# Three-layer feature-interaction network over 39 embeddings with a dense top

A Trainium2 kernel in raw Bass, and a series of changes to it. Each change is traced through the code, then its result is given.

The kernel scores 512 rows in four groups of 128, each group as four tiles of 512 columns, with one instruction stream per engine and semaphores as the only order between them. GpSimd gathers embeddings; the tensor engine transposes them into PSUM, and scalar and vector split them into high and low parts in `x0_cols`. For each tile the tensor engine replicates rows with selector matrices into three `rep` banks, vector forms products in `z`, scalar and GpSimd or vector split those into `z_hi` and `z_lo`, and the tensor engine contracts them into `acc0` and `acc1`. Sync, with scalar for one rotation of the first tile, rotates the first-layer result `x1_rot` by DMA, and the two `side` banks stage transposes, third-layer sums and the dense top. A preamble step with place -1 computes the first tile's first layer before `run_steps` starts.

## The inputs

The reference program's inputs, by name, type and shape:

~~~text
dense_ctx: float32 [512, 16]
ids: int32 [512, 39]
tbl_0: float32 [1250, 16]
tbl_1: float32 [12500, 16]
tbl_2: float32 [1250, 16]
tbl_3: float32 [1000, 16]
tbl_4: float32 [125000, 16]
tbl_5: float32 [1000, 16]
tbl_6: float32 [12500, 16]
tbl_7: float32 [12500, 16]
tbl_8: float32 [1000, 16]
tbl_9: float32 [1250, 16]
tbl_10: float32 [12500, 16]
tbl_11: float32 [1250, 16]
tbl_12: float32 [1000, 16]
tbl_13: float32 [1250, 16]
tbl_14: float32 [1000, 16]
tbl_15: float32 [1000, 16]
tbl_16: float32 [12500, 16]
tbl_17: float32 [1250, 16]
tbl_18: float32 [12500, 16]
tbl_19: float32 [1250, 16]
tbl_20: float32 [125000, 16]
tbl_21: float32 [1000, 16]
tbl_22: float32 [1000, 16]
tbl_23: float32 [12500, 16]
tbl_24: float32 [1000, 16]
tbl_25: float32 [1250, 16]
tbl_26: float32 [1250, 16]
tbl_27: float32 [1250, 16]
tbl_28: float32 [12500, 16]
tbl_29: float32 [12500, 16]
tbl_30: float32 [12500, 16]
tbl_31: float32 [125000, 16]
tbl_32: float32 [12500, 16]
tbl_33: float32 [12500, 16]
tbl_34: float32 [12500, 16]
tbl_35: float32 [125000, 16]
tbl_36: float32 [1000, 16]
tbl_37: float32 [125000, 16]
tbl_38: float32 [12500, 16]
W_top1: float32 [400, 512]
b_top1: float32 [512]
W_top2: float32 [512, 256]
b_top2: float32 [256]
W_top3: float32 [256, 1]
L0_rec_f0: float32 [1521, 128]
L0_rec_f1: float32 [4992, 128]
L0_rec_f2: float32 [4992, 128]
~~~

## The kernel

This version passes the check below.

~~~python
from contextlib import ExitStack
import numpy as np
import concourse.bass as bass
from concourse import mybir
F32 = mybir.dt.float32
F32R = mybir.dt.float32r
I32 = mybir.dt.int32
ALU = mybir.AluOpType
ACT = mybir.ActivationFunctionType
AX_X = mybir.AxisListType.X
B = 512
F = 39
D = 16
M = 128
P = 128
FEATURES = 3 * M + 16
H1, H2 = 512, 256
COLS = 512
BLK = 8
GROUPS = B // P
TPG = 4
TILES = GROUPS * TPG
NBLK = COLS // P
LO = 64
KX = LO + F
FG = 10
ROT = 4
C0 = 7
FS = F + 1
SEL_REP = 0
SEL_A = FG
SEL_B = FG + 1
NSEL = FG + 1 + C0
SEL_COLS = NSEL * P + FS
UNITS = FG + 2
SPLIT = 3
WHOLE0 = 3
ITEMS = FG + 1 + C0
AHEAD = 4
def items_of(step):
    cross = [("L1", g) for g in range(FG)]
    if step.place == TILES - 1:
        return cross
    if step.place < 0:
        return [None] * FG + [("A", 0)] + [("B", c) for c in range(C0)]
    first = L0_AT[step.q]
    return cross[:first] + [("A", 0)] + [("B", c) for c in range(C0)] + cross[first:]
def unit_of(step, k):
    items = items_of(step)
    kind, n = items[k]
    if kind == "B":
        at = items.index(("A", 0))
        return at + (0 if n <= WHOLE0 else 1)
    at = items.index(("A", 0)) if ("A", 0) in items else len(items)
    return k if k < at else k - ITEMS + UNITS
def splits_at(item):
    return item is not None and (item[0] == "L1" or item in (("B", 2), ("B", C0 - 1)))
def contracts_at(item):
    return item is not None and (item[0] == "L1" or item in (("B", WHOLE0), ("B", C0 - 1)))
class Step:
    def __init__(self, value, place, group):
        self.value, self.place, self.group = value, place, group
    @property
    def q(self):
        return self.place % TPG
    def back(self, n=1):
        return Step(self.value - n, self.place - n, None)
def units_through(step, u):
    return step.value * UNITS + (2 + u + 1)
def reps_through(step, k):
    return step.value * ITEMS + (1 + C0 + k + 1)
def products_through(step, k, part=1):
    count = {"L1": 2, "A": 0, "B": 1}
    names = items_of(step)[:k + 1]
    here = sum(count[it[0]] for it in names if it is not None)
    if names[-1] is not None and names[-1][0] == "L1" and part == 0:
        here -= 1
    if step.place < 0:
        return here
    return step.value * (2 * FG + C0) + (C0 + here)
def fields_before(q, u):
    order = (3, 0, 1, 2)
    return sum(sum(GATHER_AT[x]) for x in order[:order.index(q)]) + sum(GATHER_AT[q][:u])
def ring(u):
    return u % 3
def bank(k):
    return (1 + C0 + k) % 3
S_AT_LAST = (1, 2, 3, 4, 5)
L0_AT = (4, 4, 4, 4)
S_AT = {0: (1, 3, 4, 5, 6), 1: (1, 3, 5, 7, 9), 2: (1, 3, 5, 7, 9), 3: (1, 3, 5, 7, 9)}
L2_AT = (8, 10, 12)
TOP_AT = (14, 16, 17)
PREP_AT = (13, 13, 14, 15)
X0D_AT = (13, 14)
L2_CUT = (0, 13, 26, F)
DIAG_AT = {0: 13, 1: 13, 2: 13, 3: 13}
LAG = 2
X1_LAG = 1
WARM = (12, 12, 18)
GATHER_AT = {
    3: (0, 0, 1, 0, 2, 1, 1, 1, 1, 1, 1, 0),
    0: (1, 1, 1, 1, 2, 2, 1, 2, 2, 2, 2, 1),
    1: (0, 1, 1, 0, 1, 1, 1, 1, 0, 1, 1, 0),
    2: (0, 1, 0, 1, 1, 1, 0, 0, 0, 0, 0, 0),
}
LAST_GATHER = 2 * TPG - 2
def cross_network(nc, ids, tables, w0a, w0b, w1, w1_w, w2, wt1, bt1, wt2, bt2, wt3, dense_t, selectors, identity, mask8, out):
    with ExitStack() as ctx:
        def sb(name, shape, dt=F32):
            return ctx.enter_context(nc.sbuf_tensor(name, shape, dt))
        def ps(name, shape):
            return ctx.enter_context(nc.psum_tensor(name, shape, F32))
        def sem(name):
            return ctx.enter_context(nc.semaphore(name))
        w1_hi = sb("w1_hi", [P, FG * SPLIT, M], F32R)
        w1_lo = sb("w1_lo", [P, FG * SPLIT, M], F32R)
        w1_whole = sb("w1_whole", [P, FG, M])
        w0_hi = sb("w0_hi", [P, C0, M], F32R)
        w0_lo = sb("w0_lo", [P, C0, M], F32R)
        w0_whole = sb("w0_whole", [P, M])
        w2_sb = sb("w2_sb", [P, F, M])
        wt1_sb = sb("wt1_sb", [P, 4, H1])
        wt2_sb = sb("wt2_sb", [P, H1 // P, H2])
        wt3_sb = sb("wt3_sb", [P, H2 // P])
        bt1_sb = sb("bt1_sb", [P, H1 // P])
        bt2_sb = sb("bt2_sb", [P, H2 // P])
        sel = sb("sel", [KX, SEL_COLS], F32R)
        ident = sb("ident", [P, P])
        mask_sb = sb("mask_sb", [P, BLK])
        tick = sb("tick", [1, 1])
        ids_now = sb("ids_now", [P, F], I32)
        emb = sb("emb", [P, F, D])
        x0_cols = sb("x0_cols", [KX, TPG * COLS], F32R)
        x0_last = sb("x0_last", [KX, COLS], F32R)
        x0_three = sb("x0_three", [P, COLS])
        x0_rows = sb("x0_rows", [P, TPG * NBLK, FS])
        z = sb("z", [P, 2, SPLIT, COLS])
        z_whole = sb("z_whole", [P, 3, COLS])
        z_hi = sb("z_hi", [P, 3, SPLIT, COLS], F32R)
        z_lo = sb("z_lo", [P, 3, SPLIT, COLS], F32R)
        x1_rot = sb("x1_rot", [P, 2, ROT, COLS])
        x2_sb = sb("x2_sb", [P, COLS])
        x2_rows = sb("x2_rows", [P, NBLK, P])
        diag = sb("diag", [P, NBLK, BLK, FS])
        s_sb = sb("s_sb", [P, FS, P])
        r0_tile = sb("r0_tile", [P, 2, NBLK * BLK])
        r0_sb = sb("r0_sb", [P, P])
        r2_sb = sb("r2_sb", [P, P])
        dense_sb = sb("dense_sb", [16, P])
        h1_sb = x2_rows
        h2_sb = sb("h2_sb", [P, H2 // P, P])
        y_sb = sb("y_sb", [1, P])
        w1_raw = s_sb[:, 0:FG * SPLIT, :]
        zf = z[:, :, :, :].rearrange("p a b n -> p (a b n)")
        w0a_raw = x1_rot[:, 0, :, :].rearrange("p a n -> p (a n)")[:, 0:C0 * M].rearrange("p (c m) -> p c m", c=C0)
        w0b_raw = x1_rot[:, 0, :, :].rearrange("p a n -> p (a n)")[:, C0 * M:2 * C0 * M].rearrange("p (c m) -> p c m", c=C0)
        w0_raw = x1_rot[:, 1, :, :].rearrange("p a n -> p (a n)")[:, 0:C0 * M].rearrange("p (c m) -> p c m", c=C0)
        sel_raw = zf[0:KX, 0:SEL_COLS]
        rep = [ps(f"rep{i}", [P, COLS]) for i in range(3)]
        acc0 = ps("acc0", [P, COLS])
        acc1 = [ps(f"acc1_{i}", [P, COLS]) for i in range(2)]
        side = [ps("side_t", [P, COLS]), ps("side_s", [P, COLS])]
        ids_in = sem("ids_in")
        weights_in = sem("weights_in")
        w1_in = sem("w1_in")
        nearly = sem("nearly")
        top_in = sem("top_in")
        dense_in = sem("dense_in")
        blank = sem("blank")
        w0_sum = sem("w0_sum")
        w_hi_done = sem("w_hi_done")
        w_lo_done = sem("w_lo_done")
        gathered = sem("gathered")
        prep_t = sem("prep_t")
        cols_hi = sem("cols_hi")
        cols_lo = sem("cols_lo")
        rows_t = sem("rows_t")
        rows_in = sem("rows_in")
        last_in = sem("last_in")
        rep_ready = sem("rep_ready")
        three_in = sem("three_in")
        prod = sem("prod")
        hi_two = sem("hi_two")
        hi_third = sem("hi_third")
        lo_pool = sem("lo_pool")
        lo_dve = sem("lo_dve")
        unit_done = sem("unit_done")
        x1_in = sem("x1_in")
        x1_turned = sem("x1_turned")
        r0_done = sem("r0_done")
        r0_in = sem("r0_in")
        x2_in = sem("x2_in")
        x2_t = sem("x2_t")
        x2_rows_in = sem("x2_rows_in")
        diag_in = sem("diag_in")
        s_ready = sem("s_ready")
        s_in = sem("s_in")
        r2_ready = sem("r2_ready")
        r2_in = sem("r2_in")
        h1_ready = sem("h1_ready")
        h1_in = sem("h1_in")
        h2_ready = sem("h2_ready")
        h2_in = sem("h2_in")
        y_ready = sem("y_ready")
        y_in = sem("y_in")
        y_out = sem("y_out")
        def prep_bank(g, dq):
            first = isinstance(g, int) and g == 0
            return (side + acc1)[dq] if first else side[dq % 2]
        def turn_quadrants(eng, b, r):
            cut = P - 32 * r
            eng.dma_start(x1_rot[0:cut, b, r, :], x1_rot[32 * r:P, b, 0, :]).then_inc(x1_turned, 16)
            eng.dma_start(x1_rot[cut:P, b, r, :], x1_rot[0:32 * r, b, 0, :]).then_inc(x1_turned, 16)
        block = ctx.enter_context(nc.Block())
        def run_steps(eng, step_of):
            for n in range(TPG - 1):
                step_of(Step(n, n, 0))
            with eng.Fori(0, GROUPS - 2) as g:
                for n in range(TPG - 1, 2 * TPG - 1):
                    step_of(Step(g * TPG + n, n, g + n // TPG))
            for n in range(TILES - TPG - 1, TILES):
                step_of(Step(n, n, n // TPG))
        def wait_low(eng, step, u):
            eng.wait_ge(lo_pool, units_through(step, u))
            eng.wait_ge(lo_dve, units_through(step, u))
        @block.sync
        def _(sp):
            def turn_x1(value, b, rotations=range(1, ROT)):
                sp.wait_ge(x1_in, value + 1)
                for r in rotations:
                    turn_quadrants(sp, b, r)
            def store_y(g):
                sp.wait_ge(y_in, g + 1)
                sp.dma_start(out[bass.ds(g * P, P), :].rearrange("b o -> o b"), y_sb[:, :]).then_inc(y_out, 16)
            def load_dense(g):
                sp.dma_start(dense_sb[:, :], dense_t[:, bass.ds(g * P, P)]).then_inc(dense_in, 16)
            def load_ids(g):
                sp.dma_start(ids_now[:, :], ids[bass.ds(g * P, P), :]).then_inc(ids_in, 16)
            load_ids(0)
            sp.dma_start(sel_raw, selectors[0:KX, :]).then_inc(weights_in, 16)
            sp.dma_start(w0a_raw, w0a).then_inc(weights_in, 16)
            sp.dma_start(w0b_raw, w0b).then_inc(weights_in, 16)
            sp.dma_start(ident[:, :], identity).then_inc(weights_in, 16)
            sp.dma_start(mask_sb[:, :], mask8).then_inc(weights_in, 16)
            sp.dma_start(w1_raw, w1).then_inc(w1_in, 16)
            sp.dma_start(w1_whole[:, :, :], w1_w).then_inc(top_in, 16)
            sp.dma_start(w2_sb[:, :, :], w2).then_inc(top_in, 16)
            sp.dma_start(wt1_sb[:, 0:3, :], wt1[0:3 * P, :].rearrange("(c p) n -> p c n", p=P)).then_inc(top_in, 16)
            sp.dma_start(wt1_sb[0:16, 3, :], wt1[3 * P:FEATURES, :]).then_inc(top_in, 16)
            sp.dma_start(wt2_sb[:, :, :], wt2.rearrange("(c p) n -> p c n", p=P)).then_inc(top_in, 16)
            sp.dma_start(wt3_sb[:, :], wt3).then_inc(top_in, 16)
            sp.dma_start(bt1_sb[:, :], bt1).then_inc(top_in, 16)
            sp.dma_start(bt2_sb[:, :], bt2).then_inc(top_in, 16)
            load_dense(0)
            sp.wait_ge(gathered, 16 * F)
            load_ids(1)
            turn_x1(0, 0, (3, 2))
            def one_step(step):
                if step.q == 3 and step.place <= LAST_GATHER:
                    sp.wait_ge(gathered, step.group * (16 * F) + 32 * F)
                    load_ids(step.group + 2)
                if step.place < TILES - 1:
                    turn_x1(step.value + 1, (step.place + 1) % 2)
                if step.q == 0 and step.place > 0:
                    store_y(step.group - 1)
                    sp.wait_ge(y_out, step.group * 16)
                    load_dense(step.group)
            run_steps(sp, one_step)
            store_y(GROUPS - 1)
            sp.wait_ge(y_out, 16 * GROUPS)
        @block.gpsimd
        def _(pool):
            def gather(f):
                pool.indirect_dma_start(
                    out=emb[:, f, :], out_offset=None, in_=tables[f][:, :],
                    in_offset=bass.IndirectOffsetOnAxis(ap=ids_now[:, f:f + 1], axis=0),
                ).then_inc(gathered, 16)
            def low_part(step, u):
                pool.wait_ge(hi_two, units_through(step, u))
                if step.place >= 0 and not (step.place == 0 and u == 0):
                    pool.wait_ge(unit_done, units_through(step, u - 3))
                pool.tensor_tensor(z_lo[:, ring(u), 0:2, :], z[:, u % 2, 0:2, :], z_hi[:, ring(u), 0:2, :].bitcast(F32),
                                   ALU.subtract).then_inc(lo_pool, 1)
            def one_step(step):
                counts = GATHER_AT[step.q] if step.place <= LAST_GATHER else [0] * UNITS
                for u in range(FG if step.place == TILES - 1 else UNITS):
                    if counts[u] and step.q == 3 and not any(counts[:u]):
                        pool.wait_ge(prep_t, step.group * 4 + 8)
                        pool.wait_ge(ids_in, step.group * 16 + 48)
                    low_part(step, u)
                    for f in range(fields_before(step.q, u), fields_before(step.q, u + 1)):
                        if counts[u]:
                            gather(f)
            pool.wait_ge(ids_in, 16)
            for f in range(F):
                if f == F - 5:
                    pool.memset(tick[:, :], 0.0).then_inc(nearly, 1)
                gather(f)
            before = Step(-1, -1, -1)
            for u in range(FG, UNITS):
                low_part(before, u)
            pool.wait_ge(prep_t, 4)
            pool.wait_ge(ids_in, 32)
            for f in range(sum(GATHER_AT[3])):
                gather(f)
            run_steps(pool, one_step)
        def block_view(ap):
            return ap.rearrange("p (k d b) -> p d k b", d=D, b=BLK)
        @block.scalar
        def _(act):
            def copy(dst, src):
                return act.activation(dst, src, ACT.Copy)
            def columns_hi(g, dq):
                act.wait_ge(prep_t, g * 4 + (dq + 1))
                copy(block_view(x0_cols[0:F, :])[:, 4 * dq:4 * dq + 4],
                     prep_bank(g, dq)[0:F, :].rearrange("p (d k b) -> p d k b", d=4, b=BLK)).then_inc(cols_hi, 1)
            def rows(g, i):
                act.wait_ge(rows_t, g * 2 + (i + 1))
                copy(x0_rows[:, 8 * i:8 * i + 8, :],
                     side[i][:, 0:8 * FS].rearrange("p (k f) -> p k f", f=FS)).then_inc(rows_in, 1)
            def three(step, k):
                act.wait_ge(rep_ready, reps_through(step, k))
                if step.place >= 0:
                    prev = step.back()
                    act.wait_ge(prod, products_through(prev, items_of(prev).index(("B", C0 - 1))))
                copy(x0_three[:, :], rep[bank(k)][:, :]).then_inc(three_in, 1)
            def high_part(step, k):
                u = unit_of(step, k)
                act.wait_ge(prod, products_through(step, k))
                if step.place >= 0 and not (step.place == 0 and u == 0):
                    act.wait_ge(unit_done, units_through(step, u - 3))
                copy(z_hi[:, ring(u), 0:2, :], z[:, u % 2, 0:2, :]).then_inc(hi_two, 1)
                copy(z_hi[:, ring(u), 2, :], z[:, u % 2, 2, :]).then_inc(hi_third, 1)
            def x1_out(step, u):
                act.wait_ge(unit_done, units_through(step, u))
                if step.place >= 1:
                    act.wait_ge(prod, products_through(step.back(), ITEMS - 1))
                copy(x1_rot[:, (step.place + 1) % 2, 0, :], acc0[:, :]).then_inc(x1_in, 1)
            def x2_out(value, b):
                act.wait_ge(unit_done, value * UNITS + (2 + UNITS) if b is not None else 2 + UNITS * value + FG)
                if not (isinstance(value, int) and value == 0):
                    act.wait_ge(x2_t, value)
                copy(x2_sb[:, :], acc1[b if b is not None else value % 2][:, :]).then_inc(x2_in, 1)
            def x2_rows_out(value, after_top):
                act.wait_ge(x2_t, value + 1)
                if not (isinstance(value, int) and value == 0):
                    act.wait_ge(s_ready, value * NBLK)
                if after_top is not None:
                    act.wait_ge(h2_ready, after_top)
                copy(x2_rows[:, :, :], side[0][:, :].rearrange("p (k m) -> p k m", m=P)).then_inc(x2_rows_in, 1)
            def s_out(value, q, blk, groups_read):
                act.wait_ge(s_ready, value * NBLK + (blk + 1))
                if groups_read is not None:
                    act.wait_ge(r2_ready, groups_read)
                    act.wait_ge(h1_ready, groups_read)
                at = 32 * q + BLK * blk
                copy(s_sb[:, :, at:at + BLK],
                     side[(blk + 1) % 2][:, 0:BLK * FS].rearrange("p (b f) -> p f b", f=FS)).then_inc(s_in, 1)
            def r2_out(g):
                act.wait_ge(r2_ready, g + 1)
                copy(r2_sb[:, :], side[0][:, 0:P]).then_inc(r2_in, 1)
            def h1_out(g):
                act.wait_ge(h1_ready, g + 1)
                for c in range(H1 // P):
                    act.activation(h1_sb[:, c, :], side[1][:, c * P:(c + 1) * P], ACT.Relu,
                                   bias=bt1_sb[:, c:c + 1]).then_inc(h1_in, 1)
            def h2_out(g):
                act.wait_ge(h2_ready, g + 1)
                for c in range(H2 // P):
                    act.activation(h2_sb[:, c, :], side[0][:, c * P:(c + 1) * P], ACT.Relu,
                                   bias=bt2_sb[:, c:c + 1]).then_inc(h2_in, 1)
            def y_out_of(g):
                act.wait_ge(y_ready, g + 1)
                copy(y_sb[:, :], side[1][0:1, 0:P]).then_inc(y_in, 1)
            def one_step(step):
                items = items_of(step)
                last = len(items) - 1
                due = {k: [] for k in range(last + 1)}
                if step.place > 0:
                    tile, q = step.value - 1, (step.q - 1) % TPG
                    due[1].append(lambda: x2_out(tile, (step.place - 1) % 2))
                    at = S_AT_LAST if step.place == TILES - 1 else S_AT[step.q]
                    after_top = step.group if step.q == 1 and step.place > 1 else None
                    due[at[0] + LAG].append(lambda: x2_rows_out(tile, after_top))
                    for i in range(NBLK):
                        read = step.group if step.q == 1 and step.place > 1 else None
                        due[min(at[1 + i] + LAG, last)].append(lambda i=i, read=read: s_out(tile, q, i, read))
                if step.q == 0 and step.place > 0:
                    g = step.group - 1
                    due[L2_AT[-1] + LAG].append(lambda: r2_out(g))
                    due[min(TOP_AT[0] + LAG, last)].append(lambda: h1_out(g))
                    due[min(TOP_AT[1] + LAG, last)].append(lambda: h2_out(g))
                    due[min(TOP_AT[2] + LAG, last)].append(lambda: y_out_of(g))
                if step.q == 2 and step.place <= LAST_GATHER:
                    for dq in range(4):
                        due[PREP_AT[dq] + LAG].append(lambda dq=dq: columns_hi(step.group + 1, dq))
                if step.q == 3 and step.place < TILES - 1:
                    for i in range(2):
                        def rows_after_diag(i=i):
                            act.wait_ge(diag_in, step.value + 1)
                            rows(step.group + 1, i)
                        due[min(X0D_AT[i] + LAG, last)].append(rows_after_diag)
                if ("B", C0 - 1) in items:
                    k = items.index(("B", C0 - 1))
                    due[min(k + X1_LAG, last)].append(lambda k=k: x1_out(step, unit_of(step, k)))
                if step.q == 2:
                    act.wait_ge(rep_ready, reps_through(step.back(), 0))
                    act.wait_ge(cols_lo, step.group * 4 + 4)
                    act.wait_ge(cols_hi, step.group * 4 + 4)
                    copy(x0_last[:, :], x0_cols[:, 3 * COLS:4 * COLS]).then_inc(last_in, 1)
                for k, item in enumerate(items):
                    if item[0] == "A":
                        three(step, k)
                    if splits_at(item):
                        high_part(step, k)
                    for f in due[k]:
                        f()
                if step.q == 0 and step.place > 0:
                    act.wait_ge(h1_ready, step.group)
                act.wait_ge(r0_done, step.value + 1)
                copy(r0_sb[:, 32 * step.q:32 * step.q + 32], r0_tile[:, step.place % 2, :]).then_inc(r0_in, 1)
            act.wait_ge(weights_in, 80)
            copy(sel[:, :], sel_raw).then_inc(w_hi_done, 1)
            act.wait_ge(w0_sum, 1)
            copy(w0_hi[:, :, :], w0_raw).then_inc(w_hi_done, 1)
            act.wait_ge(w1_in, 16)
            copy(w1_hi[:, :, :], w1_raw).then_inc(w_hi_done, 1)
            act.wait_ge(blank, 1)
            for dq in range(4):
                columns_hi(0, dq)
            before = Step(-1, -1, -1)
            for k, item in enumerate(items_of(before)):
                if item == ("A", 0):
                    three(before, k)
                    for i in range(2):
                        rows(0, i)
                elif splits_at(item):
                    high_part(before, k)
            act.wait_ge(w_lo_done, 1)
            x1_out(before, UNITS - 1)
            act.wait_ge(x1_in, 1)
            turn_quadrants(act, 0, 1)
            run_steps(act, one_step)
            x2_out(TILES - 1, None)
            x2_rows_out(TILES - 1, None)
            for i in range(NBLK):
                s_out(TILES - 1, TPG - 1, i, None)
            r2_out(GROUPS - 1)
            h1_out(GROUPS - 1)
            h2_out(GROUPS - 1)
            y_out_of(GROUPS - 1)
        @block.vector
        def _(dve):
            def columns_lo(g, dq):
                dve.wait_ge(cols_hi, g * 4 + (dq + 1))
                d = slice(4 * dq, 4 * dq + 4)
                dve.tensor_tensor(block_view(x0_cols[LO:LO + F, :])[:, d],
                                  prep_bank(g, dq)[0:F, :].rearrange("p (d k b) -> p d k b", d=4, b=BLK),
                                  block_view(x0_cols[0:F, :].bitcast(F32))[:, d], ALU.subtract).then_inc(cols_lo, 1)
            def product(step, k):
                kind, n = items_of(step)[k]
                u = unit_of(step, k)
                b = bank(k)
                dve.wait_ge(rep_ready, reps_through(step, k))
                free_whole = step.place >= 0 and not (step.place == 0 and u == 0)
                if kind == "L1":
                    if n == 0:
                        dve.wait_ge(x1_turned, step.value * 96 + 96)
                    x1 = x1_rot[:, step.place % 2, :, :]
                    if free_whole:
                        dve.wait_ge(unit_done, units_through(step, u - 3))
                    dve.tensor_tensor(z_whole[:, ring(u), :], rep[b][:, :], x1[:, SPLIT, :], ALU.mult).then_inc(prod, 1)
                    wait_low(dve, step, u - 2)
                    dve.tensor_tensor(z[:, u % 2, :, :], rep[b][:, None, :].to_broadcast([P, SPLIT, COLS]),
                                      x1[:, 0:SPLIT, :], ALU.mult).then_inc(prod, 1)
                else:
                    if n == 0:
                        dve.wait_ge(three_in, step.value + 2)
                    if n == WHOLE0:
                        if free_whole:
                            dve.wait_ge(unit_done, units_through(step, u - 3))
                        dst = z_whole[:, ring(u), :]
                    else:
                        i = n if n < WHOLE0 else n - WHOLE0 - 1
                        if i == 0 and step.place >= 0:
                            wait_low(dve, step, u - 2)
                        dst = z[:, u % 2, i, :]
                    dve.tensor_tensor(dst, rep[b][:, :], x0_three[:, :], ALU.mult).then_inc(prod, 1)
            def low_part(step, u):
                dve.wait_ge(hi_third, units_through(step, u))
                if step.place >= 0 and not (step.place == 0 and u == 0):
                    dve.wait_ge(unit_done, units_through(step, u - 3))
                dve.tensor_tensor(z_lo[:, ring(u), 2, :], z[:, u % 2, 2, :], z_hi[:, ring(u), 2, :].bitcast(F32),
                                  ALU.subtract).then_inc(lo_dve, 1)
            def spread_rows(step):
                dve.wait_ge(rows_in, step.group * 2 + 2)
                if step.place > 0:
                    dve.wait_ge(s_ready, step.value * NBLK)
                q = step.q
                dve.tensor_tensor(diag[:, :, :, :],
                                  x0_rows[:, 4 * q:4 * q + 4, None, :].to_broadcast([P, NBLK, BLK, FS]),
                                  mask_sb[:, None, :, None].to_broadcast([P, NBLK, BLK, FS]),
                                  ALU.mult).then_inc(diag_in, 1)
            def sum_x1(step):
                dve.wait_ge(x1_in, step.value + 2)
                if step.place >= 1:
                    dve.wait_ge(r0_in, step.value)
                b = (step.place + 1) % 2
                dve.tensor_reduce(r0_tile[:, b, :].rearrange("p (k b) -> p k b", b=BLK),
                                  x1_rot[:, b, 0, :].rearrange("p (k d b) -> p k b d", d=D, b=BLK),
                                  AX_X, ALU.add).then_inc(r0_done, 1)
            def one_step(step):
                items = items_of(step)
                last = len(items) - 1
                due = {k: [] for k in range(last + 1)}
                due[min(DIAG_AT[step.q], last)].append(lambda: spread_rows(step))
                if step.q == 2 and step.place <= LAST_GATHER:
                    for dq in range(4):
                        due[min(PREP_AT[dq] + LAG + 1, last)].append(lambda dq=dq: columns_lo(step.group + 1, dq))
                if ("B", C0 - 1) in items:
                    due[min(items.index(("B", C0 - 1)) + 5, last)].append(lambda: sum_x1(step))
                for k, item in enumerate(items):
                    if item[0] != "A":
                        product(step, k)
                    if k > 0 and splits_at(items[k - 1]):
                        low_part(step, unit_of(step, k - 1))
                    elif k == 0 and step.place > 0:
                        low_part(step, -1)
                    for f in due[k]:
                        f()
            dve.memset(x0_cols[32:LO, :].bitcast(F32), 1.0).then_inc(blank, 1)
            dve.wait_ge(weights_in, 80)
            dve.tensor_tensor(w0_raw, w0a_raw, w0b_raw, ALU.add).then_inc(w0_sum, 1)
            dve.tensor_tensor(w0_whole[:, :], w0a_raw[:, WHOLE0, :], w0b_raw[:, WHOLE0, :], ALU.add).then_inc(w0_sum, 1)
            dve.wait_ge(w_hi_done, 2)
            dve.tensor_tensor(w0_lo[:, :, :], w0_raw, w0_hi[:, :, :].bitcast(F32), ALU.subtract).then_inc(w_lo_done, 1)
            dve.wait_ge(w_hi_done, 3)
            dve.tensor_tensor(w1_lo[:, :, :], w1_raw, w1_hi[:, :, :].bitcast(F32),
                              ALU.subtract).then_inc(w_lo_done, 1)
            for dq in range(4):
                columns_lo(0, dq)
            before = Step(-1, -1, -1)
            for k, item in enumerate(items_of(before)):
                if item is not None and item[0] == "B":
                    product(before, k)
            for u in range(FG, UNITS):
                low_part(before, u)
            sum_x1(before)
            run_steps(dve, one_step)
            low_part(Step(TILES - 1, TILES - 1, None), FG - 1)
        @block.tensor
        def _(pe):
            def columns_t(g, dq):
                for i in range(4):
                    mm = pe.matmul(prep_bank(g, dq)[0:F, i * P:(i + 1) * P], emb[:, :, 4 * dq + i], ident[:, :],
                                   start=True, stop=True)
                mm.then_inc(prep_t, 1)
            def rows_of(g, i):
                pe.wait_ge(cols_hi, g * 4 + 4)
                pe.wait_ge(cols_lo, g * 4 + 4)
                for k in range(8):
                    at = (8 * i + k) * P
                    mm = pe.matmul(side[i][:, k * FS:(k + 1) * FS], x0_cols[:, at:at + P], sel[:, NSEL * P:SEL_COLS],
                                   start=True, stop=True)
                mm.then_inc(rows_t, 1)
            def replicate(step, k):
                n_items = len(items_of(step))
                if k >= n_items:
                    if step.place == TILES - 1:
                        return
                    step = Step(step.value + 1, step.place + 1, None)
                    k -= n_items
                kind, n = items_of(step)[k]
                prev, j = (step, k - 3) if k >= 3 else (step.back(), k - 3 + ITEMS)
                old = items_of(prev)[j]
                if old is not None:
                    if old[0] == "A":
                        pe.wait_ge(three_in, prev.value + 2)
                    else:
                        pe.wait_ge(prod, products_through(prev, j))
                q = step.q if kind == "L1" else (step.q + 1) % TPG
                if kind == "A" and q == 0:
                    pe.wait_ge(cols_hi, step.group * 4 + 8)
                    pe.wait_ge(cols_lo, step.group * 4 + 8)
                cols = x0_last[:, :] if kind == "L1" and q == 3 else x0_cols[:, q * COLS:(q + 1) * COLS]
                which = {"L1": SEL_REP + n, "A": SEL_A, "B": SEL_B + n}[kind]
                pe.matmul(rep[bank(k)][:, :], sel[:, which * P:(which + 1) * P], cols,
                          start=True, stop=True).then_inc(rep_ready, 1)
            def contract(step, k, between=lambda: None):
                kind, n = items_of(step)[k]
                u = unit_of(step, k)
                s = ring(u)
                whole = True
                if kind == "L1":
                    acc, hi, lo, chunks = acc1[step.place % 2], w1_hi, w1_lo, range(SPLIT * n, SPLIT * n + SPLIT)
                    opens, closes, w_whole = n == 0, n == FG - 1, w1_whole[:, n, :]
                    if opens and step.place >= 2:
                        pe.wait_ge(x2_in, step.value - 1)
                else:
                    acc, hi, lo, chunks = acc0, w0_hi, w0_lo, (0, 1, 2) if n == WHOLE0 else (4, 5, 6)
                    opens, closes, w_whole = n == WHOLE0, n != WHOLE0, w0_whole[:, :]
                    whole = n == WHOLE0
                    if opens and step.place >= 0:
                        pe.wait_ge(x1_in, step.value + 1)
                if whole:
                    pe.wait_ge(prod, products_through(step, k, 0))
                    pe.matmul(acc[:, :], w_whole, z_whole[:, s, :], start=opens, stop=False)
                pe.wait_ge(hi_two, units_through(step, u))
                for i, c in enumerate(chunks):
                    if i == 2:
                        pe.wait_ge(hi_third, units_through(step, u))
                    pe.matmul(acc[:, :], hi[:, c, :], z_hi[:, s, i, :], start=False, stop=False)
                    pe.matmul(acc[:, :], lo[:, c, :], z_hi[:, s, i, :], start=False, stop=False)
                between()
                wait_low(pe, step, u)
                for i, c in enumerate(chunks):
                    mm = pe.matmul(acc[:, :], hi[:, c, :], z_lo[:, s, i, :], start=False,
                                   stop=closes and i == SPLIT - 1)
                mm.then_inc(unit_done, 1)
            def x2_transpose(value):
                pe.wait_ge(x2_in, value + 1)
                for i in range(NBLK):
                    mm = pe.transpose(side[0][:, i * P:(i + 1) * P], x2_sb[:, i * P:(i + 1) * P], ident[:, :])
                mm.then_inc(x2_t, 1)
            def s_block(value, i):
                if i == 0:
                    pe.wait_ge(x2_rows_in, value + 1)
                    pe.wait_ge(diag_in, value + 1)
                elif i > 1:
                    pe.wait_ge(s_in, value * NBLK + (i - 1))
                pe.matmul(side[(i + 1) % 2][:, 0:BLK * FS], x2_rows[:, i, :], diag[:, i, :, :].rearrange("p b f -> p (b f)"),
                          start=True, stop=True).then_inc(s_ready, 1)
            def layer2(g, i):
                if i == 0:
                    pe.wait_ge(s_in, g * (TPG * NBLK) + TPG * NBLK)
                    pe.wait_ge(top_in, 128)
                for f in range(L2_CUT[i], L2_CUT[i + 1]):
                    mm = pe.matmul(side[0][:, 0:P], w2_sb[:, f, :], s_sb[:, f, :], start=f == 0, stop=f == F - 1)
                if i == 2:
                    mm.then_inc(r2_ready, 1)
            def top1(g):
                pe.wait_ge(r2_in, g + 1)
                pe.wait_ge(r0_in, g * TPG + TPG)
                pe.wait_ge(dense_in, g * 16 + 16)
                for c in range(H1 // P):
                    cut = slice(c * P, (c + 1) * P)
                    for i, x in enumerate((r0_sb[:, :], s_sb[:, F, :], r2_sb[:, :])):
                        pe.matmul(side[1][:, cut], wt1_sb[:, i, cut], x, start=i == 0, stop=False)
                    mm = pe.matmul(side[1][:, cut], wt1_sb[0:16, 3, cut], dense_sb[:, :], start=False, stop=True)
                mm.then_inc(h1_ready, 1)
            def top2(g):
                pe.wait_ge(h1_in, g * 4 + 4)
                for c in range(H2 // P):
                    cut = slice(c * P, (c + 1) * P)
                    for i in range(H1 // P):
                        mm = pe.matmul(side[0][:, cut], wt2_sb[:, i, cut], h1_sb[:, i, :], start=i == 0, stop=i == 3)
                mm.then_inc(h2_ready, 1)
            def top3(g):
                pe.wait_ge(h2_in, g * 2 + 2)
                for i in range(H2 // P):
                    mm = pe.matmul(side[1][0:1, 0:P], wt3_sb[:, i:i + 1], h2_sb[:, i, :], start=i == 0, stop=i == 1)
                mm.then_inc(y_ready, 1)
            def one_step(step):
                items = items_of(step)
                jobs = {k: [] for k in range(len(items))}
                if step.q == 2:
                    jobs[len(items) - AHEAD - 1].append(lambda: pe.wait_ge(last_in, step.group + 1))
                if step.q == 2 and step.place <= LAST_GATHER:
                    g = step.group + 1
                    def prepare(dq):
                        if dq == 0:
                            pe.wait_ge(gathered, g * (16 * F) + 16 * F)
                        if dq < 2:
                            pe.wait_ge(s_in, step.value * NBLK)
                        else:
                            pe.wait_ge(cols_lo, g * 4 + (dq - 1))
                        columns_t(g, dq)
                    for dq in range(4):
                        jobs[PREP_AT[dq]].append(lambda dq=dq: prepare(dq))
                if step.q == 3 and step.place < TILES - 1:
                    g = step.group + 1
                    def tile_rows(i):
                        pe.wait_ge(s_in, step.value * NBLK)
                        rows_of(g, i)
                    for i in range(2):
                        jobs[X0D_AT[i]].append(lambda i=i: tile_rows(i))
                if step.place > 0:
                    tile = step.value - 1
                    at = S_AT_LAST if step.place == TILES - 1 else S_AT[step.q]
                    def turn():
                        if step.q == 3 and step.place < TILES - 1:
                            pe.wait_ge(cols_lo, step.group * 4 + 7)
                        elif step.q == 1 and step.place > 1:
                            pe.wait_ge(h2_in, step.group * 2)
                        elif step.q == 0:
                            pe.wait_ge(rows_in, step.group * 2 + 2)
                        elif step.place > 1:
                            pe.wait_ge(s_in, tile * NBLK)
                        x2_transpose(tile)
                    def first_block():
                        if step.q == 3 and step.place < TILES - 1:
                            pe.wait_ge(cols_lo, step.group * 4 + 8)
                        elif step.q == 1 and step.place > 1:
                            pe.wait_ge(y_in, step.group)
                        s_block(tile, 0)
                    jobs[at[0]].append(turn)
                    jobs[at[1]].append(first_block)
                    for i in range(1, NBLK):
                        jobs[at[1 + i]].append(lambda i=i: s_block(tile, i))
                if step.q == 0 and step.place > 0:
                    g0 = step.group - 1
                    for i in range(3):
                        jobs[L2_AT[i]].append(lambda i=i: layer2(g0, i))
                    for k, f in zip(TOP_AT, (top1, top2, top3)):
                        jobs[k].append(lambda f=f: f(g0))
                for k, item in enumerate(items):
                    if contracts_at(item):
                        contract(step, k, lambda: replicate(step, k + AHEAD))
                    else:
                        replicate(step, k + AHEAD)
                    for job in jobs[k]:
                        job()
            def keep_warm(n):
                for _ in range(n):
                    pe.matmul(acc0[:, :], sel[:, 0:P], sel[:, P:P + COLS], start=True, stop=True)
            pe.wait_ge(weights_in, 80)
            pe.wait_ge(w_hi_done, 2)
            pe.wait_ge(nearly, 1)
            keep_warm(WARM[0])
            pe.wait_ge(gathered, 16 * F)
            for dq in range(4):
                columns_t(0, dq)
            keep_warm(WARM[1])
            pe.wait_ge(cols_lo, 4)
            before = Step(-1, -1, -1)
            for k in range(FG, FG + 3):
                replicate(before, k)
            rows_of(0, 0)
            rows_of(0, 1)
            replicate(before, FG + 3)
            pe.wait_ge(w_lo_done, 2)
            pe.wait_ge(w0_sum, 2)
            pe.wait_ge(top_in, 128)
            for k in range(FG, ITEMS):
                if k + AHEAD < ITEMS + 3:
                    replicate(before, k + AHEAD)
                if contracts_at(items_of(before)[k]):
                    contract(before, k)
            pe.wait_ge(x1_in, 1)
            keep_warm(WARM[2])
            replicate(before, ITEMS + 3)
            run_steps(pe, one_step)
            pe.wait_ge(s_in, (TILES - 1) * NBLK)
            x2_transpose(TILES - 1)
            for i in range(NBLK):
                s_block(TILES - 1, i)
            for i in range(3):
                layer2(GROUPS - 1, i)
            top1(GROUPS - 1)
            top2(GROUPS - 1)
            top3(GROUPS - 1)
def selector_matrices():
    s = np.zeros((F + 1, SEL_COLS), np.float32)
    for g in range(FG):
        for j in range(4):
            if 4 * g + j < F:
                s[4 * g + j, (SEL_REP + g) * P + 32 * j:(SEL_REP + g) * P + 32 * j + 32] = 1.0
    for r in range(3):
        for f in range(F):
            s[f, SEL_A * P + F * r + f] = 1.0
    for c in range(C0):
        for r in range(3):
            if 3 * c + r <= F // 2:
                for f in range(F):
                    s[(f + 3 * c + r) % F, (SEL_B + c) * P + F * r + f] = 1.0
    for f in range(FS):
        s[f, NSEL * P + f] = 1.0
    full = np.zeros((P, SEL_COLS), np.float32)
    full[0:F + 1] = s
    full[LO:LO + F] = s[0:F]
    return full
def kernel(**inputs):
    import concourse.bacc as bacc
    from concourse.bass_utils import run_bass_kernel_spmd
    f0 = np.asarray(inputs["L0_rec_f0"]).reshape(F, F, M)
    f1 = np.asarray(inputs["L0_rec_f1"]).reshape(F, M, M)
    f2 = np.asarray(inputs["L0_rec_f2"]).reshape(F, M, M)
    w0a = np.zeros((P, C0, M), np.float32)
    w0b = np.zeros((P, C0, M), np.float32)
    for c in range(C0):
        for r in range(3):
            shift = 3 * c + r
            if shift <= F // 2:
                f = np.arange(F)
                w0a[F * r:F * r + F, c] = f0[f, (f + shift) % F]
                if shift:
                    w0b[F * r:F * r + F, c] = f0[(f + shift) % F, f]
    w1 = np.zeros((P, FG * SPLIT, M), np.float32)
    w1_w = np.zeros((P, FG, M), np.float32)
    for g in range(FG):
        for j in range(4):
            if 4 * g + j < F:
                for r in range(ROT):
                    at = 32 * ((j + r) % 4)
                    dst = w1[:, SPLIT * g + r] if r < SPLIT else w1_w[:, g]
                    dst[32 * j:32 * j + 32] = f1[4 * g + j, at:at + 32]
    position = np.arange(P)
    mask8 = (position[:, None] % BLK == np.arange(BLK)[None, :]).astype(np.float32)
    arrays = {
        "ids": np.asarray(inputs["ids"]),
        **{f"tbl_{f}": np.asarray(inputs[f"tbl_{f}"]) for f in range(F)},
        "w0a": w0a, "w0b": w0b, "w1": w1, "w1_w": w1_w,
        "w2": np.ascontiguousarray(f2.transpose(1, 0, 2)),
        "W_top1": np.asarray(inputs["W_top1"]),
        "b_top1": np.ascontiguousarray(np.asarray(inputs["b_top1"]).reshape(H1 // P, P).T),
        "W_top2": np.asarray(inputs["W_top2"]),
        "b_top2": np.ascontiguousarray(np.asarray(inputs["b_top2"]).reshape(H2 // P, P).T),
        "W_top3": np.ascontiguousarray(np.asarray(inputs["W_top3"]).reshape(H2 // P, P).T),
        "dense_t": np.ascontiguousarray(np.asarray(inputs["dense_ctx"]).T),
        "selectors": selector_matrices(),
        "identity": np.eye(P, dtype=np.float32),
        "mask8": mask8,
    }
    nc = bacc.Bacc("TRN2", target_bir_lowering=False, num_devices=1)
    ap = {name: nc.dram_tensor(f"in_{name}_dram", a.shape, mybir.dt.from_np(a.dtype), kind="ExternalInput").ap()
          for name, a in arrays.items()}
    y = nc.dram_tensor("out_0_dram", (B, 1), F32, kind="ExternalOutput").ap()
    cross_network(nc, ap["ids"], [ap[f"tbl_{f}"] for f in range(F)], ap["w0a"], ap["w0b"], ap["w1"], ap["w1_w"], ap["w2"],
                  ap["W_top1"], ap["b_top1"], ap["W_top2"], ap["b_top2"], ap["W_top3"], ap["dense_t"],
                  ap["selectors"], ap["identity"], ap["mask8"], y)
    r = run_bass_kernel_spmd(nc, [{f"in_{name}_dram": a for name, a in arrays.items()}], core_ids=[0])
    return r.results[0]["out_0_dram"]
~~~

## The check

Each version is built for the chip and then run in the instruction-level simulator with its race detector on. The run must end, and the outputs must be finite and agree with the reference within bounds. A version can fail by a data race (a PSUM bank conflict among them), a semaphore race, a deadlock, NaN or inf, wrong values, a read of memory that it has not written, or a refusal by the build. The simulator fills memory that was never written with NaN and refuses most reads of bytes that still belong to an earlier tile.

## Change 1, to the kernel above

~~~diff
--- before.py
+++ after.py
@@ -96,7 +96,6 @@
 DIAG_AT = {0: 13, 1: 13, 2: 13, 3: 13}
 LAG = 2
 X1_LAG = 1
-WARM = (12, 12, 18)
 GATHER_AT = {
     3: (0, 0, 1, 0, 2, 1, 1, 1, 1, 1, 1, 0),
     0: (1, 1, 1, 1, 2, 2, 1, 2, 2, 2, 2, 1),
@@ -720,24 +719,19 @@
                         replicate(step, k + AHEAD)
                     for job in jobs[k]:
                         job()
-            def keep_warm(n):
-                for _ in range(n):
-                    pe.matmul(acc0[:, :], sel[:, 0:P], sel[:, P:P + COLS], start=True, stop=True)
             pe.wait_ge(weights_in, 80)
-            pe.wait_ge(w_hi_done, 2)
-            pe.wait_ge(nearly, 1)
-            keep_warm(WARM[0])
             pe.wait_ge(gathered, 16 * F)
             for dq in range(4):
+                if dq > 1:
+                    pe.wait_ge(cols_lo, dq - 1)
                 columns_t(0, dq)
-            keep_warm(WARM[1])
             pe.wait_ge(cols_lo, 4)
-            before = Step(-1, -1, -1)
-            for k in range(FG, FG + 3):
-                replicate(before, k)
+            pe.wait_ge(w_hi_done, 2)
             rows_of(0, 0)
             rows_of(0, 1)
-            replicate(before, FG + 3)
+            before = Step(-1, -1, -1)
+            for k in range(FG, FG + AHEAD):
+                replicate(before, k)
             pe.wait_ge(w_lo_done, 2)
             pe.wait_ge(w0_sum, 2)
             pe.wait_ge(top_in, 128)
@@ -746,8 +740,6 @@
                     replicate(before, k + AHEAD)
                 if contracts_at(items_of(before)[k]):
                     contract(before, k)
-            pe.wait_ge(x1_in, 1)
-            keep_warm(WARM[2])
             replicate(before, ITEMS + 3)
             run_steps(pe, one_step)
             pe.wait_ge(s_in, (TILES - 1) * NBLK)
~~~

The change drops the warm-up matmuls and their waits on `nearly` and `x1_in`, makes the first group's later `columns_t` calls wait on `cols_lo`, and issues `rows_of` before the opening replications. Two things are to be checked: whether `acc0` is still copied by `x1_out` before a later `contract` reopens it, and whether the tensor engine's new order can advance against scalar's `three`-then-`rows` order.

`contract(before, k)` fills `acc0` at the items `("B", 3)` and `("B", 6)`; `x1_out(before, UNITS - 1)` copies it out and raises `x1_in` to 1. The next matmul into `acc0` opens the sum of step 0, and `contract` sets `pe.wait_ge(x1_in, step.value + 1)` in front of it, a wait for 1. That matmul covers the whole bank with `start=opens`, so it needs nothing that the warm-up matmuls left there. The copy therefore precedes the reopening.

The new waits for `cols_lo` at 1 and 2 are met by `columns_lo(0, 0)` and `columns_lo(0, 1)`, which follow `prep_t` 1 and 2 through `cols_hi`. Both `rows_of` calls need only `cols_hi` and `cols_lo` at 4 and `w_hi_done` at 2. `replicate` at items 10, 11 and 12 finds `None` three places back and waits for no earlier item, and item 10's own waits for `cols_hi` and `cols_lo` at 4 are already met; item 10 raises `rep_ready` to 1, which `three` awaits. Item 13 waits for `three_in` at 1, which that copy raises. Scalar then enters `rows`, whose `rows_t` counts come from matmuls issued ahead of every replication, so both engines advance.

Verdict: it passes the check.

Result: the version passed the check.

## Change 2, to the kernel above

~~~diff
--- before.py
+++ after.py
@@ -455,7 +455,7 @@
                 dve.wait_ge(cols_hi, g * 4 + (dq + 1))
                 d = slice(4 * dq, 4 * dq + 4)
                 dve.tensor_tensor(block_view(x0_cols[LO:LO + F, :])[:, d],
-                                  prep_bank(g, dq)[0:F, :].rearrange("p (d k b) -> p d k b", d=4, b=BLK),
+                                  side[dq % 2][0:F, :].rearrange("p (d k b) -> p d k b", d=4, b=BLK),
                                   block_view(x0_cols[0:F, :].bitcast(F32))[:, d], ALU.subtract).then_inc(cols_lo, 1)
             def product(step, k):
                 kind, n = items_of(step)[k]
@@ -516,7 +516,7 @@
                 due[min(DIAG_AT[step.q], last)].append(lambda: spread_rows(step))
                 if step.q == 2 and step.place <= LAST_GATHER:
                     for dq in range(4):
-                        due[min(PREP_AT[dq] + LAG + 1, last)].append(lambda dq=dq: columns_lo(step.group + 1, dq))
+                        due[PREP_AT[dq] + LAG].append(lambda dq=dq: columns_lo(step.group + 1, dq))
                 if ("B", C0 - 1) in items:
                     due[min(items.index(("B", C0 - 1)) + 5, last)].append(lambda: sum_x1(step))
                 for k, item in enumerate(items):
~~~

The change makes `columns_lo` read `side[dq % 2]` in place of `prep_bank(g, dq)`, and schedules its in-loop calls at `PREP_AT[dq] + LAG`. Two things are to be checked: whether `columns_lo` reads, for every group and `dq`, the bank that `columns_t` filled and `columns_hi` read, and whether its earlier slot leaves the waits on `cols_hi` and `cols_lo` satisfiable.

`columns_t` and `columns_hi` take their bank from `prep_bank`, which for the integer group 0 returns `(side + acc1)[dq]`: `side[0]`, `side[1]`, `acc1[0]`, `acc1[1]`. `columns_lo` now takes `side[dq % 2]`, so at `dq` 2 and 3 it reads banks that still hold embedding components 0 to 7; `rows_of` refills them only after `cols_lo` reaches 4. The low rows for components 8 to 11 become components 0 to 3 minus the high part of 8 to 11. `full[LO:LO + F] = s[0:F]` makes every selection add high and low, so 8 to 11 turn into copies of 0 to 3, and 12 to 15 into copies of 4 to 7. For later groups `prep_bank` also gives `side[dq % 2]`, and all three agree.

The in-loop slots become 15, 15, 16 and 17, those of `columns_hi`. `prep_t` comes from tensor items 13, 13, 14 and 15, and `prepare(2)` at item 14 needs only `columns_lo(g, 0)`, fed by item 13. Every wait is met, so the program ends with output rows 0 to 127 computed from wrong components.

Verdict: it gives wrong values.

Result: the version gave wrong values.

~~~text
output 0 (512, 1): relative error 7.204e-01 (under 2e-2 is asked for); farthest at (67, 0): 19.471710205078125 for 8.733295440673828
~~~

## Change 3, on top of change 1

~~~diff
--- before.py
+++ after.py
@@ -96,6 +96,7 @@
 DIAG_AT = {0: 13, 1: 13, 2: 13, 3: 13}
 LAG = 2
 X1_LAG = 1
+WARM = (12, 4, 18)
 GATHER_AT = {
     3: (0, 0, 1, 0, 2, 1, 1, 1, 1, 1, 1, 0),
     0: (1, 1, 1, 1, 2, 2, 1, 2, 2, 2, 2, 1),
@@ -427,12 +428,12 @@
             act.wait_ge(blank, 1)
             for dq in range(4):
                 columns_hi(0, dq)
+            for i in range(2):
+                rows(0, i)
             before = Step(-1, -1, -1)
             for k, item in enumerate(items_of(before)):
                 if item == ("A", 0):
                     three(before, k)
-                    for i in range(2):
-                        rows(0, i)
                 elif splits_at(item):
                     high_part(before, k)
             act.wait_ge(w_lo_done, 1)
@@ -551,7 +552,7 @@
         def _(pe):
             def columns_t(g, dq):
                 for i in range(4):
-                    mm = pe.matmul(prep_bank(g, dq)[0:F, i * P:(i + 1) * P], emb[:, :, 4 * dq + i], ident[:, :],
+                    mm = pe.matmul(side[dq % 2][0:F, i * P:(i + 1) * P], emb[:, :, 4 * dq + i], ident[:, :],
                                    start=True, stop=True)
                 mm.then_inc(prep_t, 1)
             def rows_of(g, i):
~~~

The change adds a `WARM` tuple, moves scalar's first `rows` calls ahead of `three`, and makes `columns_t` write `side[dq % 2]`. Two things are to be checked: whether scalar's `rows` before `three` matches the order in which the tensor engine raises `rows_t` and `rep_ready`, and whether `columns_hi` and `columns_lo` read the banks that `columns_t` writes for every group and `dq`.

The tensor engine calls `rows_of(0, 0)` and `rows_of(0, 1)` after `cols_lo` reaches 4 and `w_hi_done` reaches 2, then replicates items 10 to 13. Scalar's `rows` waits for `rows_t` at 1 and 2, and `three` for `rep_ready` at 1, so scalar's new order is the order in which the tensor engine raises them. `WARM` has no reader in this version. The first place holds.

For group 0, `columns_t` at `dq` 2 now writes `side[0]`, after `cols_lo` reaches 1, and raises `prep_t` to 3. `columns_hi(0, 2)` waits for that count and then reads `prep_bank(0, 2)`, which is `(side + acc1)[2]`, the bank `acc1[0]`. The first matmuls into `acc1[0]` belong to `contract` of tile 0, and the tensor engine reaches them only after `cols_lo` at 4, which is downstream of this very copy. So scalar reads a bank that no instruction has written. On a chip it would take whatever an earlier kernel in the same process left, or 0.0 in a fresh one, since the Trainium skill's page "PSUM — Partial Sum Buffer" says nothing resets the data within a process. `columns_lo(0, 2)` and both `dq` 3 reads share the fault, but come later.

Verdict: it reads memory that it has not written, or goes out of bounds.

Result: the version read memory that it had not written, or went out of bounds.

~~~text
RuntimeError: Attempt to read data for psum tensor acc1_0 (id: 5) accessed memory that's uninitialized
~~~

## Change 4, on top of change 1

~~~diff
--- before.py
+++ after.py
@@ -96,6 +96,7 @@
 DIAG_AT = {0: 13, 1: 13, 2: 13, 3: 13}
 LAG = 2
 X1_LAG = 1
+WARM = (12, 4, 18)
 GATHER_AT = {
     3: (0, 0, 1, 0, 2, 1, 1, 1, 1, 1, 1, 0),
     0: (1, 1, 1, 1, 2, 2, 1, 2, 2, 2, 2, 1),
@@ -427,12 +428,12 @@
             act.wait_ge(blank, 1)
             for dq in range(4):
                 columns_hi(0, dq)
+            for i in range(2):
+                rows(0, i)
             before = Step(-1, -1, -1)
             for k, item in enumerate(items_of(before)):
                 if item == ("A", 0):
                     three(before, k)
-                    for i in range(2):
-                        rows(0, i)
                 elif splits_at(item):
                     high_part(before, k)
             act.wait_ge(w_lo_done, 1)
~~~

The change adds a `WARM` tuple and moves scalar's two opening `rows(0, i)` calls from after `three` to before the loop containing it. Two things are to be checked: whether the tensor engine can raise `rows_t` for both calls without first needing `three_in`, and whether `columns_t`, `columns_hi` and `columns_lo` finish with the `side` banks before `rows_of` refills them.

In the version it starts from, the tensor engine issues `rows_of(0, 0)` and `rows_of(0, 1)` before its first `replicate`. Each waits for `cols_hi` and `cols_lo` at 4 and ends in `mm.then_inc(rows_t, 1)`; neither tests `three_in`. Scalar has issued its four `columns_hi` copies before the moved calls, and vector its four `columns_lo` before any product, so `rows_t` reaches 1 and 2. `three` then waits for `rep_ready` at 1. `replicate` at items 10, 11 and 12 finds `None` three places back and waits for no earlier item, and item 10's own waits for `cols_hi` and `cols_lo` at 4 are already met, so that count arrives whether or not scalar has finished `rows`. Item 13 waits for `three_in` at 1, raised by `three`. No circle forms, and `WARM` has no reader.

For group 0, `prep_bank` gives `side[0]`, `side[1]`, `acc1[0]` and `acc1[1]` to writer and both readers alike. `columns_lo(0, dq)` waits for `cols_hi` at `dq + 1`, so `cols_lo` at 4 shows that all four fills and all eight reads are over. `rows_of` refills the two `side` banks only then, and `rows` copies each after its own `rows_t` count.

Verdict: it passes the check.

Result: the version passed the check.
